# A change to a kernel

A Trainium2 kernel in Tile for eight cores. Each change is traced through the code before it is run; then its result is given, and at the end why.

## The inputs

From the reference program:

~~~python
kernel_name = 'mk_conv_seq_d2_conv_nchw96_r4_8a7427'
~~~

The reference program's inputs, by name, type and shape, before any split over the cores:

~~~text
x: bfloat16 [32, 24, 56, 56]
L0_conv_conv_w: bfloat16 [24, 1, 7, 7]
L0_conv_conv_b: bfloat16 [24]
L0_conv_ln_g: bfloat16 [24]
L0_conv_ln_b: bfloat16 [24]
L0_conv_w1: bfloat16 [24, 96]
L0_conv_b1: bfloat16 [96]
L0_conv_w2: bfloat16 [96, 24]
L0_conv_b2: bfloat16 [24]
L0_conv_layer_scale: bfloat16 [24, 1, 1]
L1_conv_fc1_w: bfloat16 [24, 24]
L1_conv_fc1_b: bfloat16 [24]
L1_conv_fc1_s: bfloat16 [24]
L1_conv_fc1_t: bfloat16 [24]
L1_conv_ew: bfloat16 [48, 48]
L1_conv_eb: bfloat16 [48]
L1_conv_es: bfloat16 [48]
L1_conv_et: bfloat16 [48]
L1_conv_fc2_w: bfloat16 [24, 48]
L1_conv_fc2_b: bfloat16 [24]
L1_conv_fc2_s: bfloat16 [24]
L1_conv_fc2_t: bfloat16 [24]
~~~

## The kernel

This version passes the check below. Lines that stand in the diff are not repeated here, as marked.

~~~python
import contextlib
import ml_dtypes
import numpy as np
import concourse.bass as bass
from concourse import mybir
BF = mybir.dt.bfloat16
F16 = mybir.dt.float16
F32 = mybir.dt.float32
ACT = mybir.ActivationFunctionType
OP = mybir.AluOpType
EN = mybir.EngineType
AX = mybir.AxisListType
PSUM = bass.MemoryType.PSUM
BIG = 30000.0
NPOS = 7
CH = 448
NT = 7
def input_shard_spec():
    return {"x": (("core_a", "core_b", "hbm"), None, None, None)}
def _tables():
    p = np.arange(128)
    ident = np.eye(128, dtype=np.float32)
    neg = np.zeros((128, 64), np.float32)
    neg[p, p % 64] = -BIG
    tri = np.zeros((128, 128), np.float32)
    same = (p[:, None] // 64) == (p[None, :] // 64)
    tri[(p[:, None] <= p[None, :]) & same] = 1.0
    tri += 64.0 * ident
    rep = np.zeros((128, 128), np.float32)
    for b in range(4):
        for c in range(24):
            rep[c, 32 * b + c] = 1.0
    flip = np.zeros((128, 128), np.float32)
    for hf in range(2):
        for m in range(56):
            flip[64 * hf + m, 64 * hf + 55 - m] = 1.0
    cb = np.concatenate([ident, rep, flip, tri, neg], axis=1)
    blk = np.zeros((128, 4), np.float32)
    live = p % 32 < 24
    blk[p[live], p[live] // 32] = 1.0
    pad = np.zeros((128, 2), np.float32)
    pad[p % 32 == 24, 0] = 1.0
    pad[(p % 32 == 24) | (p % 32 == 25), 1] = 1.0
    cf = np.concatenate([ident, blk, pad], axis=1)
    return cb, cf
def kernel(tc, ins, outs):
    nc = tc.nc
    out = outs[0]
    cb_np, cf_np = _tables()
    cb_d = nc.inline_tensor(cb_np.astype(ml_dtypes.bfloat16), name="cbt")
    cf_d = nc.inline_tensor(cf_np.astype(np.float32), name="cft")
    zr_d = nc.inline_tensor(np.zeros((25, 400), ml_dtypes.bfloat16), name="zrt")
    x = ins["x"]
    with contextlib.ExitStack() as es_:
        const = es_.enter_context(tc.tile_pool(name="const", bufs=1))
        lnst = contextlib.ExitStack()
        ln = lnst.enter_context(tc.tile_pool(name="ln", bufs=1))
        mst = es_.enter_context(tc.manual_schedule(engines={EN.PE, EN.Activation, EN.DVE, EN.Pool, EN.SP}))
        cw = ln.tile([2, 12, 49], BF, name="cw")
        nc.sync.dma_start(out=cw[:].rearrange("a c k -> a (c k)"),
                          in_=ins["L0_conv_conv_w"][:, :, :, :].rearrange("(a c) o x y -> a (c o x y)", a=2))
        xs = ln.tile([128, 12, 4, 62], BF, name="xs")
# ... lines 63 to 99 stand in the diff
        nc.gpsimd.dma_start(out=cbias[:], in_=ins["L0_conv_conv_b"][:].unsqueeze(0))
        cb = const.tile([128, 576], BF, name="cb")
        ident = cb[:, 0:128]
        rep = cb[:, 128:256]
        flip = cb[:, 256:384]
        tri = cb[:, 384:512]
        negI = cb[:, 512:576].unsqueeze(1).broadcast_to([128, 7, 64])
        vn = const.tile([24, 10], BF, name="vn")
        names = ["L0_conv_ln_g", "L0_conv_ln_b", "L1_conv_fc1_s", "L1_conv_fc1_b", "L1_conv_fc1_t",
                 "L1_conv_fc2_s", "L1_conv_fc2_b", "L1_conv_fc2_t", "L0_conv_layer_scale", "L0_conv_b2"]
        def load_v(i, eng):
            a = ins[names[i]]
            a = a[:, :, :].rearrange("c a b -> c (a b)") if names[i] == "L0_conv_layer_scale" else a[:].unsqueeze(1)
            eng.dma_start(out=vn[:, i : i + 1], in_=a)
        w1n = const.tile([25, 96], BF, name="w1n")
        w2n = const.tile([96, 24], BF, name="w2n")
        fc1n = const.tile([24, 24], BF, name="fc1n")
        cf = const.tile([128, 134], F32, name="cf")
        identf = cf[:, 0:128]
        blk4 = cf[:, 128:132]
        pad1 = cf[:, 132:133]
        pad2 = cf[:, 133:134]
        for i in (8, 9, 0, 1, 2, 3, 4, 5, 6, 7):
            load_v(i, nc.gpsimd)
        nc.scalar.dma_start(out=w2n[:], in_=ins["L0_conv_w2"][:, :])
        nc.scalar.dma_start(out=fc1n[:], in_=ins["L1_conv_fc1_w"][:, :])
        nc.scalar.dma_start(out=w1n[0:24, :], in_=ins["L0_conv_w1"][:, :])
        nc.scalar.dma_start(out=w1n[24:25, :], in_=ins["L0_conv_b1"][:].unsqueeze(0))
        nc.sync.dma_start(out=cb[:], in_=cb_d[:, :])
        nc.sync.dma_start(out=cf[:], in_=cf_d[:, :])
        xc = const.tile([128, 3136], BF, name="xc")
        nc.vector.memset(xc[:], 0.0)
        for b in range(4):
            nc.sync.dma_start(out=xc[32 * b : 32 * b + 24, :], in_=x[b, :, :, :].rearrange("c h w -> c (h w)"))
        ewn = const.tile([48, 48], BF, name="ewn")
        nc.sync.dma_start(out=ewn[:], in_=ins["L1_conv_ew"][:, :])
        fc2n = const.tile([24, 48], BF, name="fc2n")
        nc.sync.dma_start(out=fc2n[:], in_=ins["L1_conv_fc2_w"][:, :])
        on = const.tile([48, 3], BF, name="on")
        for i, n in enumerate(["L1_conv_eb", "L1_conv_es", "L1_conv_et"]):
            nc.sync.dma_start(out=on[:, i : i + 1], in_=ins[n][:].unsqueeze(1))
        zT = const.tile([128, 2, 14, 2, 56], F16, name="zT")
        epsv = const.tile([128, 1], F32, name="epsv")
        nc.vector.memset(epsv[:], 1e-5)
        def ztile(name, shape, dt, dst=None):
            t_ = const.tile(shape, dt, name=name)
            nc.gpsimd.memset(t_[:], 0.0)
# ... lines 147 to 153 stand in the diff
        f1T = ztile("f1T", [24, 4, 32], F32)
        er = ztile("er", [48, 3, 32], BF)
        WA = ztile("WA", [128, 2, 64], BF)
# ... lines 157 to 163 stand in the diff
        nc.gpsimd.tensor_copy(out=identh[:], in_=flip)
        nc.gpsimd.tensor_copy(out=rep25[:, :, 0:25], in_=ident[0:25, 0:25].unsqueeze(1).broadcast_to([25, 4, 25]))
        nc.gpsimd.tensor_copy(out=f1r[:, :, 0:24], in_=fc1n[:].unsqueeze(1).broadcast_to([24, 4, 24]))
        V = const.tile([128, 10], F32, name="V")
        lng, lnb, f1s, f1b, f1t, f2s, f2b, f2t, lsv, b2v = [V[:, i : i + 1] for i in range(10)]
        lnbp = const.tile([128, 1], F32, name="lnbp")
        w2Tl = const.tile([24, 96], F32, name="w2Tl")
        F2h = const.tile([96, 24], F16, name="F2h")
        F2l = const.tile([96, 24], BF, name="F2l")
        vb = const.tile([128, 1], F32, name="vb")
        ybias = const.tile([128, 1], F32, name="ybias")
        obias = const.tile([128, 1], F32, name="obias")
        w2l = const.tile([96, 24], BF, name="w2l")
        def acopy(o, i, **kw):
# ... lines 178 to 190 stand in the diff
        def prep_fc1(pw):
            nc.tensor.matmul(pw[:, 0:24], lhsT=f1r[:].rearrange("p a b -> p (a b)"), rhs=ident[0:24, 0:24], start=True, stop=True)
            for b in range(4):
                acopy(f1bd[32 * b : 32 * b + 32, 32 * b : 32 * b + 24], pw[32 * b : 32 * b + 32, 0:24])
            acopy(f1T[:, :, 0:24], pw[0:24, 0:24].unsqueeze(1).broadcast_to([24, 4, 24]))
        def prep_F2(pw):
            nc.tensor.matmul(pw[0:96, 0:24], lhsT=w2Tl[:], rhs=f1T[:, 0, 0:24], start=True, stop=True)
            nc.vector.tensor_copy(out=F2h[:], in_=pw[0:96, 0:24])
            nc.vector.tensor_tensor(out=F2l[:], in0=pw[0:96, 0:24], in1=F2h[:], op=OP.subtract)
        def prep_yb(pw):
            nc.tensor.matmul(pw[:, 0:1], lhsT=f1T[:].rearrange("p a b -> p (a b)"), rhs=vb[0:24, :], start=True, stop=True)
            nc.vector.tensor_tensor(out=ybias[:], in0=pw[:, 0:1], in1=f1b, op=OP.add)
            nc.vector.tensor_scalar(out=ybias[:], in0=ybias[:], scalar1=f1s, scalar2=f1t, op0=OP.mult, op1=OP.add)
            nc.vector.tensor_tensor(out=ybias[:], in0=ybias[:], in1=pad2, op=OP.add)
        with tc.tile_pool(name="ps1", bufs=1, space=PSUM) as ps1, \
             tc.tile_pool(name="psw", bufs=1, space=PSUM) as psw, \
             lnst:
            cps = [ps1.tile([128, 512], F32, name=f"cp{k}", tag=f"cp{k}") for k in range(6)]
            stat = psw.tile([128, 512], F32, name="stat", tag="st")
            pw = psw.tile([128, 512], F32, name="pw", tag="pw")
            def warm(n):
# ... lines 212 to 223 stand in the diff
                                     start=True, stop=False, skip_group_check=True)
                for c4 in range(4):
                    c = 4 * i + c4
                    for dx in range(7):
                        for cg in range(2):
                            r0 = 64 * cg
                            for hf in range(2):
                                nc.tensor.matmul(
                                    cps[2 * i + cg][64 * hf : 64 * hf + 56, c4 * 112 : c4 * 112 + 112].rearrange("p (a b) -> p a b", a=2),
                                    lhsT=T[r0 : r0 + 64, (c * 7 + dx) * 64 : (c * 7 + dx) * 64 + 56],
# ... lines 234 to 256 stand in the diff
            def scale(ip):
                r = rs[:, 56 * ip : 56 * ip + 56]
                nc.vector.reciprocal(out=r, in_=r)
                for bk in range(6):
# ... lines 261 to 287 stand in the diff
            scale(1)
            for ip in range(2):
                for wq in range(4):
                    n = 4 if wq < 3 else 2
                    pz = (psw.tile([128, 4, 128], F32, name="pz", tag=("st", "pw")[wq % 2]) if ip == 0
                          else ps1.tile([128, 4, 128], F32, name="pz", tag=f"cp{wq}"))
                    for k in range(n):
                        wb = wq * 4 + k
                        nc.tensor.matmul(pz[:, k, :], lhsT=z[:, ip, 4 * wb : 4 * wb + 4, :].rearrange("p a b -> p (a b)"),
                                         rhs=identh[:], start=True, stop=True)
                    zo = zT[:, ip, wq * 4 : wq * 4 + n]
                    zi = pz[:, 0:n, :].rearrange("p k (f h) -> p k f h", f=2)[:, :, :, 0:56]
                    if ip == 0 or wq % 2 == 0:
                        nc.scalar.activation(out=zo, in_=zi, func=ACT.Identity, scale=lng, bias=lnbp[:])
                    else:
                        nc.vector.tensor_scalar(out=zo, in0=zi, scalar1=lng, scalar2=lnbp[:], op0=OP.mult, op1=OP.add)
        on32 = const.tile([48, 4], F32, name="on32")
        dw = const.tile([48, 24], F32, name="dw")
        er4 = const.tile([48, 3, 4, 32], BF, name="er4")
        def prep_edges():
            nc.vector.tensor_copy(out=on32[:, 0:3], in_=on[:])
            esv = on32[:, 1:2]
            nc.vector.tensor_scalar(out=on32[:, 3:4], in0=on32[:, 0:1], scalar1=esv, scalar2=on32[:, 2:3], op0=OP.mult, op1=OP.add)
            nc.vector.tensor_tensor(out=dw[:], in0=ewn[:, 0:24], in1=ewn[:, 24:48], op=OP.subtract)
            nc.vector.tensor_scalar(out=er[:, 0, 0:24], in0=dw[:], scalar1=esv, scalar2=None, op0=OP.mult)
            nc.vector.tensor_scalar(out=er[:, 1, 0:24], in0=ewn[:, 24:48], scalar1=esv, scalar2=None, op0=OP.mult)
            nc.vector.tensor_scalar(out=er[:, 2, 0:24], in0=ewn[:, 0:24], scalar1=esv, scalar2=None, op0=OP.mult)
            nc.vector.tensor_copy(out=er[:, 0, 24:25], in_=on32[:, 3:4])
            nc.vector.tensor_tensor(out=er[:, 0, 25:26], in0=on32[:, 3:4], in1=er[:, 0, 24:25], op=OP.subtract)
            nc.vector.tensor_copy(out=er[:, 2, 24:26], in_=er[:, 0, 24:26])
            nc.vector.tensor_copy(out=er4[:], in_=er[:].unsqueeze(2).broadcast_to([48, 3, 4, 32]))
            pe = psm.tile([128, 3, 48], F32, name="pe", tag="sm")
            for kd in range(3):
                nc.tensor.matmul(pe[:, kd, :], lhsT=er4[:, kd].rearrange("p a b -> p (a b)"), rhs=ident[0:48, 0:48], start=True, stop=True)
            for kd, W in ((1, WB), (0, WA), (2, WS)):
                for b in range(4):
                    sl = slice(32 * b, 32 * b + 32)
                    nc.vector.tensor_copy(out=W[sl, b % 2, 0:48], in_=pe[sl, kd, :])
        def prep_out():
            for j in range(2):
                nc.vector.tensor_scalar(out=f2r[:, 64 * j : 64 * j + 48], in0=fc2n[:], scalar1=f2s[0:24, :], scalar2=None, op0=OP.mult)
# ... lines 329 to 343 stand in the diff
        ov = out[:, :, :, :].rearrange("(r b) c h w -> b c r (h w)", b=4)
        cc = es_.enter_context(tc.collective(replica_groups=[list(range(8))], shared_outs=[rcv[:]], sems=NT))
        offs = [0, 128, 256, 320]
        st = [dict() for _ in range(NT)]
# ... lines 348 to 371 stand in the diff
                                     skip_group_check=True, tile_position=(0, 32 * b))
            y32 = wt(t, "y32", [128, CH], F32, 6)
            nc.scalar.activation(out=y32[:], in_=py[:], func=ACT.Identity, scale=f1s, bias=ybias[:])
            ysq = wt(t, "ysq", [128, CH], F32)
            (nc.vector if t == 0 else nc.gpsimd).tensor_tensor(out=ysq[:], in0=y32[:], in1=y32[:], op=OP.mult)
            ybf = wt(t, "ybf", [128, CH], BF, 7)
            nc.gpsimd.tensor_copy(out=ybf[:], in_=y32[:])
        def norms(t):
            ysq = st[t]["ysq"]
            pn = psm.tile([128, 4, 4], F32, name="pn", tag="sm")
            for k in range(4):
                nc.tensor.matmul(pn[:, k, :], lhsT=ysq[:, offs[k] : offs[k] + 128], rhs=blk4, start=True, stop=True)
            n2 = wt(t, "n2", [128, 16], F32)
            nc.vector.tensor_scalar(out=n2[:], in0=pn[:].rearrange("p a b -> p (a b)"), scalar1=1e-24, scalar2=None, op0=OP.max)
        def rsq(t):
            rn = wt(t, "rn", [128, 16], F32)
            nc.gpsimd.tensor_tensor(out=rn[:], in0=st[t]["n2"][:], in1=halfm[:], op=OP.pow)
            rh = wt(t, "rh", [128, 16], BF, 7)
            nc.gpsimd.tensor_copy(out=rh[:], in_=rn[:])
            rl = wt(t, "rl", [128, 16], BF, 7)
            nc.gpsimd.tensor_tensor(out=rl[:], in0=rn[:], in1=rh[:], op=OP.subtract)
        def normed(t):
            pr = psm.tile([128, CH], F32, name="pr", tag="sm")
            for k in range(4):
                for r in (st[t]["rh"], st[t]["rl"]):
                    for b in range(4):
                        nc.tensor.matmul(pr[32 * b : 32 * b + 32, offs[k] : offs[k] + 128],
                                         lhsT=r[:, 4 * k + b : 4 * k + b + 1].broadcast_to([128, 32]), rhs=ident,
                                         start=(r is st[t]["rh"]), stop=(r is st[t]["rl"]), skip_group_check=True, tile_position=(0, 32 * b))
            xn = wt(t, "xn", [128, CH], F16)
# ... lines 402 to 467 stand in the diff
                yb = ybf[64 * v : 64 * v + 64, p * 64 : p * 64 + 64].unsqueeze(1).broadcast_to([64, 8, 64])
                nc.tensor.matmul(G[64 * j : 64 * j + 64, u, :], lhsT=WA[64 * v : 64 * v + 64, u, :], rhs=yb, start=True, stop=False,
                                 skip_group_check=True, tile_position=(64 * v, 64 * j))
            for b in range(4):
                v, u = b // 2, b % 2
                j = v ^ u
                oh = OH[64 * v : 64 * v + 64, :, p * 128 + u * 64 : p * 128 + u * 64 + 64]
                nc.tensor.matmul(G[64 * j : 64 * j + 48, u, :], lhsT=Bs[64 * v : 64 * v + 64, p, u, :], rhs=oh, start=False, stop=True,
                                 skip_group_check=True, tile_position=(64 * v, 64 * j))
            nc.scalar.activation(out=H[:, 0:8, :, p * 64 : p * 64 + 64].rearrange("p k u i -> p u k i"),
# ... lines 478 to 509 stand in the diff
            ot = wt(t, "ot", [128, CH], BF)
            if on_act:
                nc.tensor.matmul(pf[:], lhsT=ident, rhs=xv, start=False, stop=True, skip_group_check=True)
                nc.scalar.activation(out=ot[:], in_=pf[:], func=ACT.Identity, bias=obias[:])
            else:
                nc.vector.scalar_tensor_tensor(out=ot[:], in0=pf[:], scalar=obias[:], in1=xv, op0=OP.add, op1=OP.add)
        def send(t):
            h0 = 8 * t
            inc = cc.remote_dma_broadcast_einops(rcv[:, :, t, :], st[t]["ot"][:], remote_sem=cc.sems[t], repeat="R p f -> S p R f")
            cc.wait_inc(cc.sems[t], inc, acquire=[rcv[:, :, t, :]])
            for b in range(4):
# ... lines 521 to 597 stand in the diff
                simil(x_)
# ... lines 599 to 601 stand in the diff
~~~

## The check

Each version is built for the chip and then run in the instruction-level simulator with its race detector on. The run must end, and the outputs must be finite and agree with the reference within bounds. A version can fail by a data race, a semaphore race, a deadlock, NaN or inf, wrong values, a read of memory that it has not written, or a refusal by the build. The simulator fills memory that was never written with NaN and refuses most reads of bytes that still belong to an earlier tile. Tile gives a tile its slot at its first write; tiles of one tag take their slots in the order in which the code first writes them, while other ready work may be reordered; a deadlock over slots is found when the kernel is built.

## Change 1, to the kernel above

~~~diff
--- before.py
+++ after.py
@@ -63,37 +63,32 @@
         xsf = xs[:].rearrange("p c b w -> p (c b) w")
         nc.vector.memset(xsf[:, :, 0:3], 0.0)
         nc.vector.memset(xsf[:, :, 59:62], 0.0)
-        qrow = ln.tile([2, 5504], BF, name="qrow")
-        nc.vector.memset(qrow[:], 0.0)
+        qz = ln.tile([2, 2752], F32, name="qz")
+        nc.vector.memset(qz[:], 0.0)
+        qrow = qz[:].bitcast(BF)
         nc.vector.tensor_copy(out=qrow[:, 57 : 57 + 5376].rearrange("a (c x y) -> a c x y", c=12, x=7)[:, :, :, 0:7],
                               in_=cw[:].rearrange("a c (y x) -> a c x y", y=7))
         ones = const.tile([128, 128], BF, name="ones")
         nc.vector.memset(ones[:], 1.0)
         ones1 = ones[0:1, :]
         T = ln.tile([128, 12 * 448], BF, name="T")
-        qap = qrow[:]
-        def load_xs(c0, c1):
+        def load_xs(c0, c1, engs):
             for b in range(4):
                 for cg in range(2):
-                    eng = nc.sync if cg == 0 else nc.scalar
-                    eng.dma_start(out=xs[64 * cg : 64 * cg + 56, c0:c1, b, 3:59],
+                    engs[cg].dma_start(out=xs[64 * cg : 64 * cg + 56, c0:c1, b, 3:59],
                                   in_=x[b, 12 * cg + c0 : 12 * cg + c1, :, :].rearrange("c h w -> h c w"))
         def load_T(c0, c1):
             n = 448 * (c1 - c0)
-            for cg in range(2):
-                eng = nc.sync if cg == 0 else nc.scalar
-                src = qrow[cg : cg + 1, 5 + 448 * c0 : 5 + 448 * c0 + n]
-                pst = src.ap[0][0]
-                eng.dma_start(out=T[64 * cg : 64 * cg + 64, 448 * c0 : 448 * c0 + n],
-                              in_=bass.AP(src.tensor, src.offset, [[pst, 1], [1, 64], [1, n]]))
+            src = qrow[0:2, 5 + 448 * c0 : 5 + 448 * c0 + n]
+            nc.sync.dma_start(out=T[:, 448 * c0 : 448 * c0 + n],
+                              in_=bass.AP(src.tensor, src.offset, [[src.ap[0][0], 2], [1, 64], [1, n]]))
         for cg in range(2):
             nc.gpsimd.dma_start(out=xs[64 * cg + 56 : 64 * cg + 64, :, :, 3:59],
                                 in_=bass.AP(zr_d, 0, [[0, 8], [56, 48], [1, 56]]))
-        load_xs(0, 4)
-        load_T(0, 1)
-        load_T(1, 2)
+        load_xs(0, 4, (nc.sync, nc.scalar))
+        load_T(0, 2)
         load_T(2, 4)
-        load_xs(4, 12)
+        load_xs(4, 12, (nc.gpsimd, nc.scalar))
         load_T(4, 8)
         load_T(8, 12)
         cbias = const.tile([1, 24], BF, name="cbias")
@@ -147,7 +142,7 @@
             return t_
         halfm = const.tile([128, 16], F32, name="halfm")
         nc.gpsimd.memset(halfm[:], -0.5)
-        w1p = ztile("w1p", [128, 4, 96], BF)
+        w1p = ztile("w1p", [128, 96], BF)
         rep25 = ztile("rep25", [25, 4, 32], BF)
         f1r = ztile("f1r", [24, 4, 32], BF)
         f1bd = ztile("f1bd", [128, 128], BF)
@@ -157,7 +152,7 @@
         WS = ztile("WS", [128, 2, 64], BF)
         WB = ztile("WB", [128, 2, 48], BF)
         f2r = ztile("f2r", [24, 128], BF)
-        fc2p = ztile("fc2p", [112, 2, 128], BF)
+        fc2p = ztile("fc2p", [112, 32], BF)
         z = ln.tile([128, 2, 56, 32], F16, name="z")
         nc.gpsimd.memset(z[:, :, :, 24:32], 0.0)
         identh = const.tile([128, 128], F16, name="identh")
@@ -178,13 +173,12 @@
             nc.scalar.activation(out=o, in_=i, func=ACT.Copy, **kw)
         def prep_v(pw):
             nc.tensor.matmul(pw[:, 0:10], lhsT=rep[0:24, :], rhs=vn[:], start=True, stop=True)
-            nc.vector.tensor_copy(out=V[:], in_=pw[:, 0:10])
-            nc.vector.tensor_tensor(out=lnbp[:], in0=lnb, in1=pad1, op=OP.add)
-            nc.vector.tensor_tensor(out=vb[:], in0=lsv, in1=b2v, op=OP.mult)
+            acopy(V[:], pw[:, 0:10])
+            nc.gpsimd.tensor_tensor(out=lnbp[:], in0=lnb, in1=pad1, op=OP.add)
+            nc.gpsimd.tensor_tensor(out=vb[:], in0=lsv, in1=b2v, op=OP.mult)
         def prep_w1(pw):
             nc.tensor.matmul(pw[:, 0:96], lhsT=rep25[:].rearrange("p a b -> p (a b)"), rhs=w1n[:], start=True, stop=True)
-            for b in range(4):
-                acopy(w1p[32 * b : 32 * b + 32, b, :], pw[32 * b : 32 * b + 32, 0:96])
+            acopy(w1p[:], pw[:, 0:96])
         def prep_w2(pw):
             nc.tensor.matmul(pw[0:24, 0:96], lhsT=w2n[:], rhs=ident[0:96, 0:96], start=True, stop=True)
             nc.scalar.activation(out=w2Tl[:], in_=pw[0:24, 0:96], func=ACT.Identity, scale=lsv[0:24, :])
@@ -212,12 +206,13 @@
                 for _ in range(n):
                     nc.tensor.matmul(pw[:].rearrange("p (a b) -> p a b", a=4), lhsT=ones[:], rhs=ones[:].unsqueeze(1).broadcast_to([128, 4, 128]),
                                      start=True, stop=True)
-            warm(26)
+            warm(14)
             sq0 = const.tile([1, 1], F32, name="sq0")
             nc.scalar.activation(out=sq0[:], in_=ones[0:1, 0:1], func=ACT.Sqrt)
             psum_ = ln.tile([128, 6, 112], F32, name="psum_")
-            sq = ln.tile([128, 6, 4, 112], BF, name="sq")
-            def conv(i, hooks={}):
+            sq = [[ln.tile([128, 4, 56], BF, name=f"sq{ip}_{k}") for k in range(6)] for ip in range(2)]
+            zc = [ln.tile([128, 4, 56], F32, name=f"zc{k}") for k in range(6)]
+            def conv(i):
                 for cg in range(2):
                     nc.tensor.matmul(cps[2 * i + cg][:, 0:448], lhsT=ones1,
                                      rhs=cbias[:, 12 * cg + 4 * i : 12 * cg + 4 * i + 4].unsqueeze(2).broadcast_to([1, 4, 112]),
@@ -234,23 +229,27 @@
                                     rhs=xs[r0 : r0 + 64, c, hf::2, dx : dx + 56],
                                     start=False, stop=(dx == 6 and c4 == 3), skip_group_check=True,
                                     tile_position=(r0, 64 * hf))
-                    for f in hooks.get(c4, ()):
-                        f()
                 for cg in range(2):
                     bk = 2 * i + cg
                     nc.vector.tensor_reduce(out=psum_[:, bk, :], in_=cps[bk][:, 0:448].rearrange("p (c n) -> p n c", c=4), axis=AX.X, op=OP.add)
                     if bk:
                         nc.vector.tensor_tensor(out=psum_[:, 0, :], in0=psum_[:, 0, :], in1=psum_[:, bk, :], op=OP.add)
             svar = (stat[:, 128:184], pw[:, 128:184])
-            def center(bk, ip):
-                sl = slice(56 * ip, 56 * ip + 56)
-                ob = cps[bk][:, 0:448].rearrange("p (c n) -> p c n", c=4)[:, :, sl]
-                nc.tensor.matmul(ob, lhsT=ident, rhs=mh[:, sl].unsqueeze(1).broadcast_to([128, 4, 56]), start=False, stop=False, skip_group_check=True)
-                nc.tensor.matmul(ob, lhsT=ident, rhs=ml[:, sl].unsqueeze(1).broadcast_to([128, 4, 56]), start=False, stop=True, skip_group_check=True)
-                nc.scalar.activation(out=sq[:, bk, :, sl], in_=ob, func=ACT.Square)
+            def bank(bk, ip):
+                return cps[bk][:, 0:448].rearrange("p (c n) -> p c n", c=4)[:, :, 56 * ip : 56 * ip + 56]
+            def center0(bk):
+                nc.vector.scalar_tensor_tensor(out=zc[bk][:], in0=psum_[:, 0, 0:56].unsqueeze(1).broadcast_to([128, 4, 56]),
+                                               scalar=-1.0 / 24, in1=bank(bk, 0), op0=OP.mult, op1=OP.add)
+                nc.scalar.activation(out=sq[0][bk][:], in_=zc[bk][:], func=ACT.Square)
+            def center1(bk):
+                for m in (mh, ml):
+                    nc.tensor.matmul(bank(bk, 1), lhsT=ident, rhs=m[:].unsqueeze(1).broadcast_to([128, 4, 56]),
+                                     start=False, stop=(m is ml), skip_group_check=True)
+            def square1(bk):
+                nc.scalar.activation(out=sq[1][bk][:], in_=bank(bk, 1), func=ACT.Square)
             def squares(bk, ip):
                 for c4 in range(4):
-                    nc.tensor.matmul(svar[ip], lhsT=ident, rhs=sq[:, bk, c4, 56 * ip : 56 * ip + 56], start=(bk == 0 and c4 == 0),
+                    nc.tensor.matmul(svar[ip], lhsT=ident, rhs=sq[ip][bk][:, c4, :], start=(bk == 0 and c4 == 0),
                                      stop=(bk == 5 and c4 == 3), skip_group_check=True)
             def rstd(ip):
                 nc.scalar.activation(out=rs[:, 56 * ip : 56 * ip + 56], in_=svar[ip], func=ACT.Sqrt, bias=epsv[:], scale=1.0 / 24)
@@ -261,27 +260,29 @@
                     c0 = 12 * (bk % 2) + 4 * (bk // 2)
                     nc.vector.tensor_tensor(
                         out=z[:, ip, :, c0 : c0 + 4].rearrange("p n c -> p c n"),
-                        in0=cps[bk][:, 0:448].rearrange("p (c n) -> p c n", c=4)[:, :, 56 * ip : 56 * ip + 56],
+                        in0=zc[bk][:] if ip == 0 else bank(bk, 1),
                         in1=r.unsqueeze(1).broadcast_to([128, 4, 56]), op=OP.mult)
-            def P(f):
-                return lambda: f(pw)
-            conv(0)
-            conv(1, {3: [P(prep_v)]})
-            conv(2, {0: [P(prep_w2)], 2: [P(prep_fc1)], 3: [P(prep_w1)]})
-            warm(7)
-            mh = ln.tile([128, 112], BF, name="mh")
-            ml = ln.tile([128, 112], BF, name="ml")
+            for i in range(3):
+                conv(i)
+            for f, pt in ((prep_v, stat), (prep_fc1, pw), (prep_w2, stat), (prep_w1, pw)):
+                f(pt)
+            mh = ln.tile([128, 56], BF, name="mh")
+            ml = ln.tile([128, 56], BF, name="ml")
             rs = ln.tile([128, 112], F32, name="rs")
-            nc.vector.tensor_scalar(out=mh[:], in0=psum_[:, 0, :], scalar1=-1.0 / 24, scalar2=None, op0=OP.mult)
-            nc.vector.scalar_tensor_tensor(out=ml[:], in0=psum_[:, 0, :], scalar=-1.0 / 24, in1=mh[:], op0=OP.mult, op1=OP.subtract)
-            for ip in range(2):
-                for bk in range(6):
-                    center(bk, ip)
-                    if bk or ip:
-                        squares((bk - 1) % 6, ip if bk else 0)
-                    if ip == 1 and bk == 1:
-                        rstd(0)
-            squares(5, 1)
+            nc.vector.tensor_scalar(out=mh[:], in0=psum_[:, 0, 56:112], scalar1=-1.0 / 24, scalar2=None, op0=OP.mult)
+            nc.vector.scalar_tensor_tensor(out=ml[:], in0=psum_[:, 0, 56:112], scalar=-1.0 / 24, in1=mh[:], op0=OP.mult, op1=OP.subtract)
+            for bk in range(6):
+                center1(bk)
+            for bk in range(6):
+                center0(bk)
+                squares(bk, 0)
+                if bk >= 4:
+                    square1(bk - 4)
+            rstd(0)
+            for bk in range(6):
+                if bk >= 2:
+                    square1(bk)
+                squares(bk, 1)
             scale(0)
             rstd(1)
             nc.scalar.activation(out=sq0[:], in_=rs[0:1, 56:57], func=ACT.Gelu)
@@ -329,15 +330,14 @@
             pf2 = psm.tile([112, 24], F32, name="pf2", tag="sm")
             nc.tensor.matmul(pf2[:], lhsT=f2r[:, 0:112], rhs=ident[0:24, 0:24], start=True, stop=True)
             for j in range(2):
-                for u in range(2):
-                    b = 2 * (j ^ u) + u
-                    nc.vector.tensor_copy(out=fc2p[64 * j : 64 * j + 48, u, 32 * b : 32 * b + 24], in_=pf2[64 * j : 64 * j + 48, :])
+                nc.vector.tensor_copy(out=fc2p[64 * j : 64 * j + 48, 0:24], in_=pf2[64 * j : 64 * j + 48, :])
             pl = psm.tile([96, 24], F32, name="pl", tag="sm")
             nc.tensor.matmul(pl[:], lhsT=w2Tl[:], rhs=identf[0:24, 0:24], start=True, stop=True)
             nc.vector.tensor_copy(out=w2l[:], in_=pl[:])
             nc.vector.tensor_scalar(out=obias[:], in0=f2s, scalar1=f2b, scalar2=f2t, op0=OP.mult, op1=OP.add)
             nc.vector.tensor_tensor(out=obias[:], in0=obias[:], in1=vb[:], op=OP.add)
-        psm = es_.enter_context(tc.tile_pool(name="psm", bufs=4, space=PSUM, reuse_waits="tile"))
+        psm = es_.enter_context(tc.tile_pool(name="psm", bufs=2, space=PSUM, reuse_waits="tile"))
+        pss = es_.enter_context(tc.tile_pool(name="pss", bufs=1, space=PSUM, reuse_waits="tile"))
         psg = es_.enter_context(tc.tile_pool(name="psg", bufs=2, space=PSUM, reuse_waits="tile"))
         wk = es_.enter_context(tc.tile_pool(name="wk", bufs=2, reuse_waits="tile"))
         rcv = const.tile([128, 8, NT, CH], BF, name="rcv")
@@ -348,24 +348,27 @@
         def wt(t, name, shape, dt, bufs=2):
             st[t][name] = wk.tile(shape, dt, name=name, bufs=bufs)
             return st[t][name]
-        def hidden(t, b):
+        def wide():
+            return psg.tile([128, 2, 512], F32, name="G")
+        def hidden(t, ip):
             h0 = 8 * t
-            if b == 0:
+            if ip == 0:
                 wt(t, "g", [96, 4, CH], F16, 7)
             g = st[t]["g"]
-            hf, ip = b % 2, b // 2
-            ph = psm.tile([96, CH], F32, name="ph", tag="sm")
-            pv4 = ph[:].rearrange("p (s r k) -> p s r k", s=7, r=8)
-            for wp in range(4):
-                nc.tensor.matmul(pv4[:, :, :, wp::4].rearrange("p s r k -> p s k r"), lhsT=w1p[:, wp, :],
-                                 rhs=zT[:, ip, :, hf, h0 : h0 + 8], start=True, stop=True, skip_group_check=True)
-            nc.scalar.activation(out=g[:, b, :], in_=ph[:], func=ACT.Gelu)
+            ph = wide()
+            for wp, hf in ((0, 0), (1, 1), (2, 0), (3, 1), (1, 0), (0, 1), (3, 0), (2, 1)):
+                nc.tensor.matmul(ph[0:96, hf, 0:CH].rearrange("p (s r k) -> p s r k", s=7, r=8)[:, :, :, wp::4].rearrange("p s r k -> p s k r"),
+                                 lhsT=w1p[32 * wp : 32 * wp + 32, :], rhs=zT[32 * wp : 32 * wp + 32, ip, :, hf, h0 : h0 + 8],
+                                 start=True, stop=True, skip_group_check=True, tile_position=(32 * wp, 0))
+            nc.scalar.activation(out=g[:, 2 * ip : 2 * ip + 2, :], in_=ph[0:96, :, 0:CH], func=ACT.Gelu)
         def ystage(t):
             h0 = 8 * t
             g = st[t]["g"]
             py = psm.tile([128, CH], F32, name="py", tag="sm")
             xv = xc[:, h0 * 56 : h0 * 56 + CH].rearrange("p (r s k) -> p s r k", r=8, s=7)
-            nc.tensor.matmul(py[:], lhsT=f1bd[:], rhs=xv, start=True, stop=False, skip_group_check=True)
+            for b in range(4):
+                nc.tensor.matmul(py[32 * b : 32 * b + 32, :], lhsT=f1bd[:, 32 * b : 32 * b + 32], rhs=xv, start=True, stop=False,
+                                 skip_group_check=True, tile_position=(0, 32 * b))
             for W in (F2h, F2l):
                 for b in range(4):
                     nc.tensor.matmul(py[32 * b : 32 * b + 24, :], lhsT=W[:], rhs=g[:, b, :], start=False, stop=(W is F2l),
@@ -402,66 +405,67 @@
             nc.vector.tensor_tensor(out=xn[:], in0=st[t]["y32"][:], in1=pr[:], op=OP.mult)
         def simil(t):
             xn = st[t]["xn"]
-            S = [psm.tile([128, CH], F32, name=f"S{v}", tag="sm") for v in range(2)]
+            S = pss.tile([128, 2, 512], F32, name="S", tag="S")
             for v in range(2):
-                nc.tensor.matmul(S[v][:].rearrange("p (s j) -> p s j", s=NPOS), lhsT=ident, rhs=negI, start=True, stop=False, skip_group_check=True)
+                for u in range(2):
+                    nc.tensor.matmul(S[64 * u : 64 * u + 64, v, 0:CH].rearrange("p (s j) -> p s j", s=NPOS),
+                                     lhsT=ident[64 * v : 64 * v + 64, 64 * v : 64 * v + 64], rhs=negI[64 * v : 64 * v + 64],
+                                     start=True, stop=False, skip_group_check=True, tile_position=(64 * v, 64 * u))
             for p in range(NPOS):
                 for b in range(4):
                     v, u = b // 2, b % 2
                     a = xn[32 * b : 32 * b + 24, p * 64 : p * 64 + 64]
-                    nc.tensor.matmul(S[v][64 * u : 64 * u + 64, p * 64 : p * 64 + 64], lhsT=a, rhs=a,
+                    nc.tensor.matmul(S[64 * u : 64 * u + 64, v, p * 64 : p * 64 + 64], lhsT=a, rhs=a,
                                      start=False, stop=(p == NPOS - 1), skip_group_check=True, tile_position=(32 * b, 64 * u))
             st[t]["S"] = S
-        def topk(t):
+        def topk(t, v):
             S = st[t]["S"]
-            m8 = wt(t, "m8", [128, 2, NPOS, 8], F32)
-            mask = wt(t, "mask", [128, NPOS, 2, 64], BF)
-            for v in range(2):
-                for p in range(NPOS):
-                    nc.vector.max(out=m8[:, v, p, :], in_=S[v][:, p * 64 : p * 64 + 64])
-                nc.vector.tensor_tensor(out=mask[:, :, v, :], in0=S[v][:].rearrange("p (s j) -> p s j", s=NPOS),
-                                        in1=m8[:, v, :, 7:8].broadcast_to([128, NPOS, 64]), op=OP.is_ge)
-        def masksT(t, h):
+            if v == 0:
+                wt(t, "m8", [128, 2, NPOS, 8], F32)
+            m8 = st[t]["m8"]
+            for p in range(NPOS):
+                nc.vector.max(out=m8[:, v, p, :], in_=S[:, v, p * 64 : p * 64 + 64])
+            if v == 1:
+                mask = wt(t, "mask", [128, NPOS, 2, 64], BF)
+                nc.vector.tensor_tensor(out=mask[:].rearrange("p s v j -> p v s j"), in0=S[:, :, 0:CH].rearrange("p v (s j) -> p v s j", s=NPOS),
+                                        in1=m8[:, :, :, 7:8].broadcast_to([128, 2, NPOS, 64]), op=OP.is_ge)
+        def masksT(t):
             mask = st[t]["mask"]
-            if h == 0:
-                wt(t, "mTs", [128, 896], BF)
-            lo_, n = 4 * h, (4 if h == 0 else 3)
-            mT = psm.tile([128, n * 128], F32, name="mT", tag="sm")
-            for k in range(n):
-                nc.tensor.matmul(mT[:, k * 128 : k * 128 + 128], lhsT=mask[:, lo_ + k].rearrange("p a b -> p (a b)"), rhs=ident,
+            mTs = wt(t, "mTs", [128, 896], BF)
+            mT = wide()[:].rearrange("p a n -> p (a n)")
+            for k in range(NPOS):
+                nc.tensor.matmul(mT[:, k * 128 : k * 128 + 128], lhsT=mask[:, k].rearrange("p a b -> p (a b)"), rhs=ident,
                                  start=True, stop=True, skip_group_check=True)
-            nc.scalar.activation(out=st[t]["mTs"][:, lo_ * 128 : (lo_ + n) * 128], in_=mT[:], func=ACT.Copy)
-        def ranks(t, h):
-            if h == 0:
-                wt(t, "rank", [128, 896], BF)
-            lo_, n = 512 * h, (512 if h == 0 else 384)
-            pR = psm.tile([128, n], F32, name="pR", tag="sm")
-            nc.tensor.matmul(pR[:], lhsT=tri, rhs=st[t]["mTs"][:, lo_ : lo_ + n], start=True, stop=True)
-            nc.scalar.activation(out=st[t]["rank"][:, lo_ : lo_ + n], in_=pR[:], func=ACT.Copy)
+            nc.scalar.activation(out=mTs[:], in_=mT[:, 0:896], func=ACT.Copy)
+        def ranks(t):
+            rank = wt(t, "rank", [128, 896], BF)
+            pR = wide()[:].rearrange("p a n -> p (a n)")
+            for c0, c1 in ((0, 512), (512, 896)):
+                nc.tensor.matmul(pR[:, c0:c1], lhsT=tri, rhs=st[t]["mTs"][:, c0:c1], start=True, stop=True)
+            nc.scalar.activation(out=rank[:], in_=pR[:, 0:896], func=ACT.Copy)
         def onehot(t, parts=((0, 896),)):
             OH = wt(t, "OH", [128, 8, 896], BF)
             for c0, c1 in parts:
                 for k in range(8):
                     nc.vector.tensor_scalar(out=OH[:, k, c0:c1], in0=st[t]["rank"][:, c0:c1], scalar1=65.0 + k, scalar2=None, op0=OP.is_equal)
-        def nodesB(t, h):
+        def nodesB(t):
             ybf = st[t]["ybf"]
-            if h == 0:
-                wt(t, "Bs", [128, NPOS, 2, 48], BF)
-            lo_, n = 4 * h, (4 if h == 0 else 3)
-            pB = psm.tile([128, n, 96], F32, name="pB", tag="sm")
-            for k in range(n):
-                p = lo_ + k
-                for v in range(2):
-                    nc.tensor.matmul(pB[64 * v : 64 * v + 64, k, :], lhsT=ybf[64 * v : 64 * v + 64, p * 64 : p * 64 + 64],
-                                     rhs=WB[64 * v : 64 * v + 64].rearrange("p a b -> p (a b)"),
-                                     start=True, stop=True, skip_group_check=True, tile_position=(64 * v, 64 * v))
-            nc.scalar.activation(out=st[t]["Bs"][:, lo_ : lo_ + n].rearrange("p k u o -> p (k u o)"),
-                                 in_=pB[:].rearrange("p k o -> p (k o)"), func=ACT.Copy)
+            Bs = wt(t, "Bs", [128, NPOS, 2, 48], BF)
+            pB = wide()
+            wb = WB[:].rearrange("p a b -> p (a b)")
+            for p in range(NPOS):
+                for c0, c1 in (((0, 48), (48, 96)) if p == 3 else ((0, 96),)):
+                    o = 96 * p + c0
+                    for v in range(2):
+                        sl = slice(64 * v, 64 * v + 64)
+                        nc.tensor.matmul(pB[sl, o // 336, o % 336 : o % 336 + c1 - c0], lhsT=ybf[sl, p * 64 : p * 64 + 64], rhs=wb[sl, c0:c1],
+                                         start=True, stop=True, skip_group_check=True, tile_position=(64 * v, 64 * v))
+            nc.scalar.activation(out=Bs[:].rearrange("p k u o -> p (k u o)").rearrange("p (h c) -> p h c", h=2), in_=pB[:, :, 0:336], func=ACT.Copy)
         def gather(t, p):
             if p == 0:
                 wt(t, "H", [112, 9, 2, CH], BF)
             ybf, Bs, OH, H = st[t]["ybf"], st[t]["Bs"], st[t]["OH"], st[t]["H"]
-            G = psg.tile([128, 2, 512], F32, name="G")
+            G = wide()
             for b in range(4):
                 v, u = b // 2, b % 2
                 j = v ^ u
@@ -478,32 +482,34 @@
                                  in_=G[0:112].rearrange("p u (k i) -> p u k i", k=8), func=ACT.Gelu)
         def selfterm(t):
             ybf, H = st[t]["ybf"], st[t]["H"]
-            G = psg.tile([128, 2, 512], F32, name="G")
+            G = wide()
             for b in range(4):
                 v, u = b // 2, b % 2
                 j = v ^ u
                 nc.tensor.matmul(G[64 * j : 64 * j + 64, u, 0:CH], lhsT=WS[64 * v : 64 * v + 64, u, :], rhs=ybf[64 * v : 64 * v + 64, :],
                                  start=True, stop=True, skip_group_check=True, tile_position=(64 * v, 64 * j))
             nc.scalar.activation(out=H[:, 8, :, :], in_=G[0:112, :, 0:CH], func=ACT.Gelu)
-        def tree0(t):
+        def tree(t):
+            HM = wt(t, "HM", [112, 2, CH], BF)
             Hf = st[t]["H"][:].rearrange("p k w n -> p k (w n)")
             M4 = wt(t, "M4", [112, 4, 896], BF, 1)
             nc.vector.tensor_tensor(out=M4[:], in0=Hf[:, 0:4], in1=Hf[:, 4:8], op=OP.max)
-        def tree(t):
-            M4 = st[t]["M4"]
-            Hf = st[t]["H"][:].rearrange("p k w n -> p k (w n)")
             nc.vector.tensor_tensor(out=M4[:, 0:2], in0=M4[:, 0:2], in1=M4[:, 2:4], op=OP.max)
             nc.vector.tensor_tensor(out=M4[:, 0], in0=M4[:, 0], in1=M4[:, 1], op=OP.max)
-            HM = wt(t, "HM", [112, 2, CH], BF)
             nc.vector.tensor_tensor(out=HM[:].rearrange("p w n -> p (w n)"), in0=M4[:, 0], in1=Hf[:, 8], op=OP.max)
+        def ok(t):
+            return 0 <= t < NT
         def final(t, on_act):
             h0 = 8 * t
             HM, g = st[t]["HM"], st[t]["g"]
             pf = psm.tile([128, CH], F32, name="pf", tag="sm")
             pfn = pf[:].rearrange("p (r s k) -> p s r k", r=8, s=7)
             xv = xc[:, h0 * 56 : h0 * 56 + CH]
-            for u in range(2):
-                nc.tensor.matmul(pfn, lhsT=fc2p[:, u, :], rhs=HM[:, u, :], start=(u == 0), stop=False, skip_group_check=True)
+            for b in range(4):
+                v, u = b // 2, b % 2
+                j = v ^ u
+                nc.tensor.matmul(pfn[32 * b : 32 * b + 32], lhsT=fc2p[64 * j : 64 * j + 48, :], rhs=HM[64 * j : 64 * j + 48, u, :], start=True, stop=False,
+                                 skip_group_check=True, tile_position=(64 * j, 32 * b))
             for b in range(4):
                 nc.tensor.matmul(pfn[32 * b : 32 * b + 24], lhsT=w2l[:], rhs=g[:, b, :], start=False, stop=not on_act,
                                  skip_group_check=True, tile_position=(0, 32 * b))
@@ -521,77 +527,73 @@
                 nc.sync.dma_start(out=ov[b, :, :, h0 * 56 : h0 * 56 + CH], in_=rcv[32 * b : 32 * b + 24, :, t, :])
         def ok(t):
             return 0 <= t < NT
-        def hid(t, bs=range(4)):
-            for b in bs:
-                hidden(t, b)
-        def two(f, t):
-            f(t, 0)
-            f(t, 1)
-        hid(0, (0, 1))
+        hidden(0, 0)
         for f in (prep_F2, prep_yb):
             f(psm.tile([128, 128], F32, name="pp", tag="sm"))
-        hid(0, (2, 3))
+        hidden(0, 1)
         ystage(0)
-        hid(1, (0,))
+        hidden(1, 0)
         norms(0)
         rsq(0)
-        hid(1, (1, 2, 3))
+        hidden(1, 1)
         ystage(1)
         prep_edges()
         normed(0)
         simil(0)
-        topk(0)
+        topk(0, 0)
+        topk(0, 1)
         norms(1)
         rsq(1)
-        hid(2)
-        two(nodesB, 0)
-        two(masksT, 0)
+        nodesB(0)
+        masksT(0)
+        hidden(2, 0)
+        ranks(0)
+        hidden(2, 1)
         ystage(2)
-        two(ranks, 0)
-        onehot(0, ((0, 512), (512, 896)))
+        onehot(0)
+        prep_out()
         normed(1)
-        norms(2)
-        rsq(2)
         simil(1)
-        prep_out()
         for i in range(NT + 1):
             a, x_, b_, c, d = i + 3, i + 2, i + 1, i, i - 1
+            e = i - 2
             if ok(c):
                 gather(c, 0)
             if ok(b_):
-                topk(b_)
+                topk(b_, 0)
             if ok(a):
-                hid(a, (0, 1))
+                hidden(a, 0)
+            if ok(x_):
+                norms(x_)
+                rsq(x_)
+            if ok(b_):
+                topk(b_, 1)
             if ok(c):
                 gather(c, 1)
             if ok(a):
-                hid(a, (2, 3))
-            if ok(x_):
-                normed(x_)
+                hidden(a, 1)
+            if ok(e):
+                final(e, not ok(a))
+                send(e)
             if ok(c):
                 gather(c, 2)
             if ok(a):
                 ystage(a)
             if ok(d):
-                tree0(d)
                 tree(d)
             if ok(b_):
-                two(masksT, b_)
+                masksT(b_)
             if ok(c):
                 gather(c, 3)
             if ok(b_):
-                two(ranks, b_)
-            if ok(a):
-                norms(a)
-                rsq(a)
+                ranks(b_)
+            if ok(x_):
+                normed(x_)
             if ok(c):
                 gather(c, 4)
             if ok(b_):
-                two(nodesB, b_)
+                nodesB(b_)
                 onehot(b_)
-            if ok(d):
-                final(d, not ok(a))
-                send(d)
             if ok(c):
                 gather(c, 5)
             if ok(x_):
@@ -599,3 +601,5 @@
             if ok(c):
                 gather(c, 6)
                 selfterm(c)
+        final(NT - 1, True)
+        send(NT - 1)
~~~

### Trace

1. Hunks in order.
 - Front end: `qz` F32 [2,2752] is viewed as BF `qrow`. `load_T` becomes one DMA for both halves, and `load_xs` takes its engines.
 - `w1p` becomes [128,96] and `fc2p` becomes [112,32].
 - `prep_v` and `prep_w1` copy through ACT, with `prep_v`'s add and mult on Pool.
 - Layer norm: `zc`, twelve `sq` tiles, and `mh`/`ml` of 56 columns. Half 0 is centred on DVE and half 1 on PE. Preps alternate `stat` and `pw`.
 - PSUM pools become `psm` 2, `pss` 1 and `psg` 2.
 - `hidden` uses row tiles; `ystage`, `simil` and `final` are tiled.
 - `topk`, `masksT`, `ranks` and `nodesB` use two-bank tiles.
 - The loop is reordered and `final` is delayed by one iteration.

2. Does the `load_T` source stay inside its row? 2752 F32 words are 5504 BF elements. The last trip (c0=8, n=1792) starts at 5+3584=3589 and ends at 3589+63+1791=5443. The source `[[src.ap[0][0], 2], [1, 64], [1, n]]` steps partitions only in dim 0, as the Trainium skill's SBUF page requires, and row cg feeds T rows 64cg to 64cg+63. The destination is [128,n] against [2,64,n], with equal counts. The zero fill already pairs [8,48,56] with [8,12,4,56], so dims need not match. An AP's dtype sits in its tensor handle, so the bitcast view carries BF. `qz` is fully zeroed before the strided copy.

3. Do the loads still cover xs? Channels 0 to 3 go on sync and scalar, 4 to 11 on gpsimd and scalar, which are plain copies. Rows 56 to 63 of each half come from `zr_d`, and the borders from the memsets.

4. Are the preps safe in `stat` and `pw`? They write columns 0:10, 0:24, 0:96 and 0:96, while svar is 128:184. Each prep is a closed start/stop group, read by ACT before the next. svar(0) lives in `stat` and svar(1) in `pw`, so neither sum's first_mm clears the other's bits. The Pool instructions read SBUF only (`V`, `pad1`).

5. Is the centring right? `psum_[:, 0]` holds the sum of six banks, or 24 channels. `center0` computes sum*(-1/24)+x with one PSUM input. `center1` adds mh and ml with start=False to columns 56:112 of each channel group, whose bits the bias matmul set on all 128 partitions. Same-bank PE and DVE accesses in one tensor are serialized by Tile. `square1` runs for bk 0 and 1 in the first loop and 2 to 5 in the second, each before `squares(bk, 1)`. `scale(0)` reads `zc` and `scale(1)` reads `bank(bk, 1)`. No instruction waits on one later in code order.

6. Is K=32 enough in `hidden`? `rep25` puts w1n, bias row included, at 32b+0..24 and zeros at 25..31; `w1p[:]` takes all 128 rows. zT row 32wp+24 is 1 through `pad1`. The removed masking is thus replaced by row slices. For every wp and both hf the slice `wp::4` covers all 448 columns, so the Gelu reads written bytes. g index 2*ip+hf equals the old b.

7. Do `hidden`'s row tiles collide? The order is (0,0),(1,1),(2,0),(3,1),(1,0),(0,1),(3,0),(2,1). Adjacent instructions alternate banks, but (0,0) and (2,0) write bank 0, quadrants 0 to 2, from row tiles 0 and 64 with one matmul between. The Trainium skill's TensorE page says distinct row groups overlap with starts about 4 ns apart, and its PSUM page says two row tiles of one tiling mode writing one bank × quadrant raise a collision. Queue order between PE instructions does not close this. The alternation separates neighbours only, so a hazard remains on silicon. Whether the check models PE-to-PE overlap at that distance is not printed; this stays open.

8. Other row tiles. In `simil`, the diagonal for (v,u) uses rows 64v to 64v+63 and the products use rows 32b inside that range, into the same bank v and quadrants 2u, 2u+1. The rows are shared, so the two tiles cannot run apart. In `final`, b=0,1,2,3 gives j=0,1,1,0 into quadrants 0 to 3, one row tile per quadrant; `w2l` follows with K=96, overlapping both. `nodesB` has one row tile per quadrant pair. `gather` is unchanged.

9. Indices of the wide tiles. `nodesB`: p=3 splits at 288+48=336 into bank 1 column 0, and p=6 sits at 240..335 of bank 1. Reading `0:336` of both banks gives 672 = 7*96. `masksT`: k=4 begins at 512, a bank edge. `ranks` splits at 512. `topk` reads S columns 0:448 of each bank, all written by the diagonal matmuls, and takes one PSUM input.

10. PSUM space: 2*2 KiB + 4 KiB + 2*4 KiB = 16 KiB, exactly eight banks, after `ps1` and `psw` close with the `with` block. In SBUF `w1p` and `fc2p` shrink, and the `ln` pool grows by about 5 KiB but closes before `wk` opens.

11. Can slots deadlock? Every `psm` and `G` tile is written and consumed inside one function. S has one slot: simil(0), both halves of topk(0), simil(1), topk(1) at i=0, then simil(2). H(i) reuses H(i-2), read by tree(i-2) at i-1. HM(i-1) reuses HM(i-3), read by final(i-3) at i-1. ysq(i+3) reuses ysq(i+1), read by norms(i+1) at i-1 or in the prologue. OH(i+1) reuses OH(i-1), finished at i-1. y32(6) reuses y32(0), read by normed(0).

12. Are all trips covered? final(e) runs for 0 at i=2 to 5 at i=7, then `final(NT - 1, True)` after tree(6) at i=7. norms(2) moves to i=0, before normed(2). prep_out precedes the first final.

13. Values of `final`: fc2p rows 64j..+47 hold fc2 scaled by f2s, and columns 24 to 31 are zero from `ztile`. Block b pairs with (j,u) through j=v^u, as the removed loop's b=2*(j^u)+u did. `ystage` splits f1bd by column block, the same product with start=True per quadrant.

14. Weighing. Space, slots, coverage and arithmetic close. The one open fault is step 7, possible rather than certain under this check; the alternating banks keep successive matmuls apart. The riskiest new access is `ph[0:96, hf, 0:CH]` from four row tiles, held only by the order tuple. The forecast is a pass, with a PSUM bank conflict as the main alternative.

Verdict before the run: it passes the check (chance of passing: 64 in 100).

### Result

The version failed with a data race.

~~~text
concourse.bass_interp.WorkerRaceCondition: Worker process crashed during simulation: 1 (exit code 1), 2 (exit code 1), 3 (exit code 1), 4 (exit code 1), 5 (exit code 1), 6 (exit code 1), 7 (exit code 1), 8 (exit code 1)
Worker 1 raised bass_rust.PsumBankConflict: PSUM bank conflict (core 0): PE WRITE(G_798) and the earlier PE WRITE(G_798) both use PSUM bank 4, partitions 0-31, and nothing orders them: the earlier instruction is PE instruction #898 and engine PE is only synchronized with PE instructions through #868. PSUM collision: two Tensor Engine matmuls from different row tiles (stationary operands at SBUF partitions 0 and 64, tiling mode 32x128) write the same PSUM bank quadrant (partitions 0-95 and 0-95) without ordering. The PE array runs different row tiles of one tiling mode concurrently; on trn2 thi [cut]
Prior Instruction I-799 :  PE Matmult wait:S[Activation_88]>=28 out=[dt.float32@G_798_set:[[1024, 96], [64, 7], [4, 2], [8, 8]]] in=[dt.float16@zT_173_set:[[3136, 32], [112, 14], [1, 8]], dt.bfloat16@w1p_178_set:[[96, 32], [1, 96]]] start_tensor_calc=True stop_tensor_calc=True tile_size=(32, 128) tile_position=(0, 0) ldweights=False  layer=timed_kernel
Current Instruction I-801 :  PE Matmult out=[dt.float32@G_798_set+2:[[1024, 96], [64, 7], [4, 2], [8, 8]]] in=[dt.float16@zT_173_set+200704:[[3136, 32], [112, 14], [1, 8]], dt.bfloat16@w1p_178_set+6144:[[96, 32], [1, 96]]] start_tensor_calc=True stop_tensor_calc=True tile_size=(32, 128) tile_position=(64, 0) ldweights=False  layer=timed_kernel
Prior Instruction Traceback:
File "kernel.py", line 530, in kernel
hidden(0, 0)
File "kernel.py", line 360, in hidden
nc.tensor.matmul(ph[0:96, hf, 0:CH].rearrange("p (s r k) -> p s r k", s=7, r=8)[:, :, :, wp::4].rearrange("p s r k -> p s k r"),
~~~

## Trying a fix

Step 7 found it: in `hidden(0, 0)`, prior I-799 (row position 0, wp=0) and current I-801 (position 64, wp=2) both write G_798, bank 4, partitions 0-95. Alternating `hf` orders neither; the text is cut after "thi". Full-height stationaries remove the differing row tiles.

~~~diff
--- before.py
+++ after.py
@@ -143,5 +143,5 @@
         halfm = const.tile([128, 16], F32, name="halfm")
         nc.gpsimd.memset(halfm[:], -0.5)
-        w1p = ztile("w1p", [128, 96], BF)
+        w1p = ztile("w1p", [128, 4, 96], BF)
         rep25 = ztile("rep25", [25, 4, 32], BF)
         f1r = ztile("f1r", [24, 4, 32], BF)
@@ -179,5 +179,6 @@
         def prep_w1(pw):
             nc.tensor.matmul(pw[:, 0:96], lhsT=rep25[:].rearrange("p a b -> p (a b)"), rhs=w1n[:], start=True, stop=True)
-            acopy(w1p[:], pw[:, 0:96])
+            for b in range(4):
+                acopy(w1p[32 * b : 32 * b + 32, b, :], pw[32 * b : 32 * b + 32, 0:96])
         def prep_w2(pw):
             nc.tensor.matmul(pw[0:24, 0:96], lhsT=w2n[:], rhs=ident[0:96, 0:96], start=True, stop=True)
@@ -359,6 +360,6 @@
             for wp, hf in ((0, 0), (1, 1), (2, 0), (3, 1), (1, 0), (0, 1), (3, 0), (2, 1)):
                 nc.tensor.matmul(ph[0:96, hf, 0:CH].rearrange("p (s r k) -> p s r k", s=7, r=8)[:, :, :, wp::4].rearrange("p s r k -> p s k r"),
-                                 lhsT=w1p[32 * wp : 32 * wp + 32, :], rhs=zT[32 * wp : 32 * wp + 32, ip, :, hf, h0 : h0 + 8],
-                                 start=True, stop=True, skip_group_check=True, tile_position=(32 * wp, 0))
+                                 lhsT=w1p[:, wp, :], rhs=zT[:, ip, :, hf, h0 : h0 + 8],
+                                 start=True, stop=True, skip_group_check=True)
             nc.scalar.activation(out=g[:, 2 * ip : 2 * ip + 2, :], in_=ph[0:96, :, 0:CH], func=ACT.Gelu)
         def ystage(t):
~~~

All eight matmuls of `hidden` now use the whole array height, so no two row tiles meet in a bank; zero blocks of `w1p` select the rows as before the change. `w1p` grows by 576 bytes per partition, back to its old size. `simil`, `final`, `nodesB` and `gather` keep one row tile of a mode per bank and quadrant. The remaining risk is a fault in the later code that the early stop hid, such as mixed tile sizes in `simil` or `final`. Chance of passing: 77 in 100.

The patched version passed the check.

The pass confirms that full-height matmuls remove the bank conflict and that no second fault stood behind it in this check; the patched version was not run on a chip. The patch cures the fault without adding order. It gives up the row slicing in `hidden` and the single copy in `prep_w1`, and keeps the two-bank `ph` with its one Gelu. The printed code shows no other place to mend.

## Why change 1 failed

The deciding rule is in the message and on the Trainium skill's PSUM page: different row tiles of one tiling mode may not write one bank × quadrant at once, and software must order them. Tile adds only queue order between two TensorE instructions that write one tile, as here.

Before the change, `lhsT=w1p[:, wp, :]` was full-height and zero outside its block, so every matmul of `hidden` used the same rows. The page measured error 1004 for such writes at four or more columns, so a run of the failing version on a chip would risk that error too.

The trace in hindsight. Step 7 had the pair and the rule, then left the question open because the check's modelling "is not printed", and step 14 relied on "the alternating banks keep successive matmuls apart". That holds for neighbours only. Step 14's "held only by the order tuple" is false, because the tuple holds nothing apart for (0,0) and (2,0): the PSUM page asks for software ordering, the TensorE page gives starts about 4 ns apart against a far longer matmul, and the check names a data race among its failures, the kind under which the result reports this bank conflict. One matmul between orders nothing. A warning that the code does not answer should have become the finding.

Step 8's "The rows are shared, so the two tiles cannot run apart" is loosely argued. The patched version leaves `simil` and `final` as the change wrote them, and it passed with those tilings.

To carry over. When a padded full-height matmul is cut into row tiles, list for each PSUM bank and quadrant which row tiles of one tiling mode write it. More than one needs a real ordering, separate banks or quadrants, or one row tile again, such as the full height back, because alternating banks in issue order is none of these.
